# Transformer layer: linear attention, cross-attention with null key, expert-choice feed-forward

A Trainium2 kernel in raw Bass, and a series of changes to it. Each change is traced through the code, then its result is given.

`attention` runs one program per engine inside a block, each but GpSimd's, which only builds constants, looping over the batches and, for cross-attention, over groups of four heads. SP loads `xb`, the context rows and the group weights and stores `x1` and `xn`; the PE does transposes and matmuls into the PSUM tensors `wide`, `duo`, `pv_ps` and `misc`; ACT and the vector engine empty PSUM and do normalisation and softmax. Inside the block, the order between engines comes from hand-placed semaphores that only count up, so the waits carry thresholds such as `b * 3 + 2` or `t * 16 + 16`, and some semaphores get an initial credit by `sem_inc`. On the vector engine, `chain.link` makes the engine wait for its own instruction. `experts` then loads `h3_dram` and `out`, picks the rows for each expert, runs the feed-forward and adds the result to `x2`.

## The inputs

The reference program's inputs, by name, type and shape:

~~~text
x: float32 [4, 512, 256]
ctx_2048: float32 [4, 1601, 512]
L0_attn_gamma: float32 [1, 1, 256]
L0_attn_beta: float32 [1, 1, 256]
L0_attn_w_qkv: float32 [256, 384]
L0_attn_w_out: float32 [128, 256]
L0_attn_b_out: float32 [256]
L0_xattn_Wq: float32 [256, 1024]
L0_xattn_Wkv: float32 [512, 2048]
L0_xattn_null_kv: float32 [2, 64]
L0_xattn_Wout: float32 [1024, 256]
L0_xattn_ln_scale: float32 [256]
L0_xattn_ln_bias: float32 [256]
L0_ffn_Wr: float32 [256, 8]
L0_ffn_br: float32 [8]
L0_ffn_W_up: float32 [4, 256, 682]
L0_ffn_b_up: float32 [4, 682]
L0_ffn_W_down: float32 [8, 682, 256]
L0_ffn_b_down: float32 [8, 256]
~~~

## The kernel

This version passes the check below. Parts that the changes do not touch are left out, as marked.

~~~python
from contextlib import ExitStack
import concourse.bass as bass
from concourse import mybir
ALU = mybir.AluOpType
ACT = mybir.ActivationFunctionType
AX = mybir.AxisListType
F32 = mybir.dt.float32
F32R = mybir.dt.float32r
I32 = mybir.dt.int32
P = 128
def build(nc, A, out):
    x_h, ctx_h = A["x"], A["ctx_2048"]
    B, S, D = x_h.shape
    CTX_LEN, CTX_DIM = ctx_h.shape[1:]
    TT = S // P
    NT = B * TT
    DC = D // P
    CC = CTX_DIM // P
    HID = A["L0_attn_w_out"].shape[0]
    LHEAD = 32
    LHEADS = HID // LHEAD
    LSCALE = LHEAD ** -0.5
    INNER = A["L0_xattn_Wq"].shape[1]
    DH = A["L0_xattn_null_kv"].shape[1]
    HEADS = INNER // DH
    XSCALE = DH ** -0.5
    HG = 4
    GROUPS = HEADS // HG
    GW = HG * DH
    PAIRS = HG // 2
    KT = (CTX_LEN + 1 + P - 1) // P
    LASTC = CTX_LEN - (KT - 1) * P
    LASTK = LASTC + 1
    KB = 4
    KCOL = (CTX_LEN + 1 + 2 * KB - 1) // (2 * KB) * 2
    KPAD = KB * KCOL
    NULL_COL = CTX_LEN - (KB - 1) * KCOL
    assert DH == 64 and S == 512 and KPAD <= KT * P and HID == P
    EXPERTS, F, _ = A["L0_ffn_W_down"].shape
    NGROUP = A["L0_ffn_W_up"].shape[0]
    SHARE = EXPERTS // NGROUP
    CAP = B * S // EXPERTS
    FC = (F + P - 1) // P
    FL = F - (FC - 1) * P
    SC = CAP // P
    REP = P // EXPERTS
    assert REP == 16
    LN_EPS, X_EPS = 1e-5, 1e-6
    RING = 4
    SIMS = HG * KT
    with ExitStack() as whole:
        def sb(name, shape, dt=F32, scope=whole):
            return scope.enter_context(nc.sbuf_tensor(name, shape, dt))
        def sem(name):
            return whole.enter_context(nc.semaphore(name))
        wide = whole.enter_context(nc.psum_tensor("wide", [P, 4, 512], F32))
        duo = whole.enter_context(nc.psum_tensor("duo", [P, 2, 512], F32))
        pv_ps = whole.enter_context(nc.psum_tensor("pv_ps", [P, 512], F32))
        misc = whole.enter_context(nc.psum_tensor("misc", [P, 512], F32))
        ident = sb("ident", [P, P])
        ones_row = sb("ones_row", [1, P])
        h3_dram = nc.dram_tensor("h3_scratch", (NT * P, D), F32, kind="Internal").ap()
# ... lines 63 to 66 left out
    def __init__(self, eng, sem, rounds_before, per_round):
        self.eng, self.sem, self.n, self.base, self.per = eng, sem, 0, rounds_before, per_round
    def link(self, ins):
        self.n += 1
        ins.then_inc(self.sem, 1)
        self.eng.wait_ge(self.sem, self.base * self.per + self.n)
    def close(self):
        assert self.n == self.per, self.n
def rsqrt_steps(dve, chain, r, t, v, eps):
    chain.link(dve.tensor_scalar(v, v, eps, None, ALU.add))
    chain.link(dve.tensor_scalar(r.bitcast(I32), v.bitcast(I32), -0.5, 1597463007.0, ALU.mult, ALU.add))
    for _ in range(4):
        chain.link(dve.tensor_tensor(t, r, r, ALU.mult))
        chain.link(dve.scalar_tensor_tensor(out=t, in0=t, scalar=-0.5, in1=v, op0=ALU.mult, op1=ALU.mult))
        chain.link(dve.scalar_tensor_tensor(out=r, in0=t, scalar=1.5, in1=r, op0=ALU.add, op1=ALU.mult))
def attention(nc, A, out, c):
# ... lines 83 to 88 left out
    LSCALE, XSCALE, LN_EPS, X_EPS = c["LSCALE"], c["XSCALE"], c["LN_EPS"], c["X_EPS"]
    PR = HEADS // 2
    CRING = 4
    with ExitStack() as scope:
        def sb(name, shape, dt=F32):
            return scope.enter_context(nc.sbuf_tensor(name, shape, dt))
        def sem(name):
            return scope.enter_context(nc.semaphore(name))
        w_qkv = sb("w_qkv", [P, DC, 3 * HID])
        w_lout = sb("w_lout", [P, D])
        gamma = sb("gamma", [P, DC])
        beta = sb("beta", [P, DC])
        b_lout = sb("b_lout", [1, D])
        w_xout = sb("w_xout", [P, PR, D])
        ln_scale = sb("ln_scale", [P, D])
        ln_bias = sb("ln_bias", [P, D])
        w_r = sb("w_r", [P, DC, EXPERTS])
        b_r = sb("b_r", [1, EXPERTS])
        null_k = sb("null_k", [1, 2, DH])
        null_v = sb("null_v", [1, HG, DH])
        null_at_k = sb("null_at_k", [1, KCOL])
        null_at_v = sb("null_at_v", [1, LASTK])
        xb = sb("xb", [P, TT, D])
        xn0 = sb("xn0", [P, TT, D])
        xn = sb("xn", [P, TT, D])
        x1 = sb("x1", [P, TT, D])
        xT = sb("xT", [P, DC, S])
        stats = sb("stats", [P, TT, 6])
        mv = sb("mv", [P, TT, 2])
        rstd = sb("rstd", [P, TT])
        newton = sb("newton", [P, TT])
        kmax = sb("kmax", [P, 1])
        ksum = sb("ksum", [P, 1])
        ksum_r = sb("ksum_r", [P, 1])
        vl = sb("vl", [P, TT, HID])
        ekn = sb("ekn", [P, TT, HID])
        kv_bd = sb("kv_bd", [P, HID])
        ctx_in = sb("ctx_in", [P, CRING, CC * P])
        ctxT = sb("ctxT", [P, CC, KT * P])
        oT = sb("oT", [P, PR, S])
        lmax = sb("lmax", [P, TT])
        lexp = sb("lexp", [P, TT, EXPERTS])
        lsum = sb("lsum", [P, TT])
        wq = sb("wq", [P, DC, GW])
        wk = sb("wk", [P, CC, GW])
        wv = sb("wv", [P, CC, GW])
        q_hi = sb("q_hi", [P, HG, S], F32R)
        q_lo = sb("q_lo", [P, HG, S], F32R)
        k_hl = sb("k_hl", [P, HG, KPAD], F32R)
        k_h1 = sb("k_h1", [P, HG, KPAD], F32R)
        v_one = sb("v_one", [P, KT, PAIRS, 3, DH])
        probs = sb("probs", [P, RING, S])
        neg_max = sb("neg_max", [P, 2, TT])
        o_sb = sb("o_sb", [P, 2, S])
        o_rec = sb("o_rec", [P, S])
        ek, qT, loT = o_sb[:, 0, :], o_sb[:, 1, :], o_rec
        consts_ready = sem("consts_ready")
        pool_chain = sem("pool_chain")
        weights_in = sem("weights_in")
        x_in, ctx_in_s = sem("x_in"), [sem(f"ctx_in_{k}") for k in range(KT)]
        x_free = sem("x_free")
        wq_in, wk_in, wv_in = sem("wq_in"), sem("wk_in"), sem("wv_in")
        dve_batch, dve_item = sem("dve_batch"), sem("dve_item")
        act_batch = sem("act_batch")
        ctx_turned, ctx_kept = sem("ctx_turned"), sem("ctx_kept")
        ln_ready, turned, turn_kept = sem("ln_ready"), sem("turned"), sem("turn_kept")
        lin_proj, lin_kmax, lin_act, lin_v = sem("lin_proj"), sem("lin_kmax"), sem("lin_act"), sem("lin_v")
        ek_turned, ek_kept, lin_kv, lin_bd = sem("ek_turned"), sem("ek_kept"), sem("lin_kv"), sem("lin_bd")
        lin_o, lin_ok, lin_out = sem("lin_o"), sem("lin_ok"), sem("lin_out")
        q_made, q_rounded, q_split = sem("q_made"), sem("q_rounded"), sem("q_split")
        k_made, k_rounded, k_split = sem("k_made"), sem("k_rounded"), sem("k_split")
        v_made, v_kept = sem("v_made"), sem("v_kept")
        max_scores, max_taken, max_turned, max_row = (
            sem("max_scores"), sem("max_taken"), sem("max_turned"), sem("max_row"))
        scores_ready, probs_ready, probs_used = sem("scores_ready"), sem("probs_ready"), sem("probs_used")
        o_kept, o_normed = sem("o_kept"), sem("o_normed")
        x_out, x2_ready, h3_ready, rows_stored = sem("x_out"), sem("x2_ready"), sem("h3_ready"), sem("rows_stored")
        logits_ready, l_shift, l_exp = sem("logits_ready"), sem("l_shift"), sem("l_exp")
        block = scope.enter_context(nc.Block())
        @block.sync
        def _(sp):
            for dst, src in (
                (w_qkv[:, :, :], A["L0_attn_w_qkv"].rearrange("(c p) f -> p c f", p=P)),
                (w_lout[:, :], A["L0_attn_w_out"]),
                (b_lout[:, :], A["L0_attn_b_out"].rearrange("(a d) -> a d", a=1)),
                (w_xout[:, :, :], A["L0_xattn_Wout"].rearrange("(c p) f -> p c f", p=P)),
                (ln_scale[:, :], A["L0_xattn_ln_scale"].rearrange("(a d) -> a d", a=1).to_broadcast([P, D])),
                (ln_bias[:, :], A["L0_xattn_ln_bias"].rearrange("(a d) -> a d", a=1).to_broadcast([P, D])),
                (w_r[:, :, :], A["L0_ffn_Wr"].rearrange("(c p) f -> p c f", p=P)),
                (b_r[:, :], A["L0_ffn_br"].rearrange("(a d) -> a d", a=1)),
            ):
                sp.dma_start(dst, src).then_inc(weights_in, 16)
            for n in range(2):
                sp.dma_start(null_k[:, n, :], A["L0_xattn_null_kv"][0:1, :]).then_inc(weights_in, 16)
            for n in range(HG):
                sp.dma_start(null_v[:, n, :], A["L0_xattn_null_kv"][1:2, :]).then_inc(weights_in, 16)
            with nc.allow_non_contiguous_dma(reason="a column of the model dimension on partitions"):
                sp.dma_start(gamma[:, :], A["L0_attn_gamma"].rearrange("a b (c p) -> p (a b c)", p=P)).then_inc(weights_in, 16)
                sp.dma_start(beta[:, :], A["L0_attn_beta"].rearrange("a b (c p) -> p (a b c)", p=P)).then_inc(weights_in, 16)
            x_v = A["x"].rearrange("b (t p) d -> b p t d", p=P)
            sp.sem_inc(rows_stored, 1)
            with sp.Fori(0, B) as b:
                sp.wait_ge(x_free, b + 1)
                sp.dma_start(xb[:, :, :], x_v[bass.ds(b, 1)].rearrange("a p t d -> p (a t) d")).then_inc(x_in, 16)
                ctx_b = A["ctx_2048"][bass.ds(b, 1)].rearrange("a s d -> (a s) d")
                for k in range(KT):
                    sp.wait_ge(ctx_turned, b * KT + max(k - CRING + 1, 0) + CRING)
                    rows = P if k < KT - 1 else LASTC
                    sp.dma_start(ctx_in[0:rows, k % CRING, :], ctx_b[k * P:k * P + rows, :]).then_inc(ctx_in_s[k], 16)
                with sp.Fori(0, GROUPS) as g:
                    sp.wait_ge(v_made, (b * GROUPS + g + 1) * KT)
                    for dst, src, base, s in ((wq, "L0_xattn_Wq", 0, wq_in), (wk, "L0_xattn_Wkv", 0, wk_in),
                                              (wv, "L0_xattn_Wkv", INNER, wv_in)):
                        w = A[src].rearrange("(c p) f -> p c f", p=P)
                        sp.dma_start(dst[:, :, :], w[:, :, bass.ds(base + g * GW, GW)]).then_inc(s, 16)
                sp.wait_ge(x2_ready, b + 1)
                sp.dma_start(out.rearrange("b (t p) d -> b p t d", p=P)[bass.ds(b, 1)].rearrange("a p t d -> p (a t) d"),
                             x1[:, :, :]).then_inc(rows_stored, 16)
                sp.wait_ge(h3_ready, b + 1)
                sp.dma_start(h3_dram.rearrange("(b t p) d -> b p t d", p=P, t=TT)[bass.ds(b, 1)]
                             .rearrange("a p t d -> p (a t) d"), xn[:, :, :]).then_inc(rows_stored, 16)
            sp.wait_ge(rows_stored, B * 32 + 1)
        @block.gpsimd
        def _(pool):
            n = 0
            def link(ins):
                nonlocal n
                n += 1
                ins.then_inc(pool_chain, 1)
                pool.wait_ge(pool_chain, n)
            link(pool.memset(ident[:, :], 0.0))
            link(pool.affine_select(out=ident[:, :], in_=ident[:, :], compare_op=ALU.not_equal, fill=1.0, base=0,
                                    pattern=[[-1, P]], channel_multiplier=1))
            link(pool.memset(ones_row[:, :], 1.0))
            link(pool.memset(null_at_k[:, :], 0.0))
            link(pool.memset(null_at_k[:, NULL_COL:KCOL], 1.0))
            link(pool.memset(null_at_v[:, :], 0.0))
            link(pool.memset(null_at_v[:, LASTC:LASTK], 1.0))
            link(pool.memset(ctxT[:, :, CTX_LEN:KT * P], 0.0))
            link(pool.memset(kv_bd[:, :], 0.0))
            link(pool.memset(v_one[:, KT - 1, :, :, :], 0.0))
            link(pool.memset(v_one[:, 0:KT - 1, :, 1, :], 1.0))
            link(pool.memset(v_one[0:LASTK, KT - 1, :, 1, :], 1.0))
            link(pool.memset(q_lo[:, :, :].bitcast(F32), 0.0))
            link(pool.memset(k_h1[DH:P, :, :].bitcast(F32), 0.0))
            link(pool.memset(k_h1[DH:DH + 1, :, :].bitcast(F32), 1.0))
            pool.nop().then_inc(consts_ready, 1)
        @block.tensor
        def _(pe):
            pe.sem_inc(ctx_turned, CRING)
            pe.sem_inc(v_made, KT)
            pe.sem_inc(probs_used, RING)
            pe.wait_ge(consts_ready, 1)
            pe.wait_ge(weights_in, 16 * 16)
            def turn_rows(src, rows):
                for ck in range(DC):
                    for i in range(rows):
                        ins = pe.transpose(wide[:, ck, i * P:(i + 1) * P], src[:, i, ck * P:(ck + 1) * P], ident[:, :])
                ins.then_inc(turned, 1)
            with pe.Fori(0, B) as b:
                for k in range(KT):
                    rows = P if k < KT - 1 else LASTC
                    pe.wait_ge(ctx_in_s[k], b * 16 + 16)
                    if k >= 2:
                        pe.wait_ge(ctx_kept, b * KT + k - 1)
                    for ck in range(CC):
                        ins = pe.transpose(duo[:, k % 2, ck * P:ck * P + rows], ctx_in[0:rows, k % CRING, ck * P:(ck + 1) * P],
                                           ident[0:rows, 0:rows])
                    ins.then_inc(ctx_turned, 1)
                pe.wait_ge(ctx_kept, b * KT + KT)
                pe.wait_ge(ln_ready, b * 3 + 1)
                turn_rows(xn, TT)
                pe.wait_ge(turn_kept, b * 3 + 1)
                for n, bank in ((0, duo[:, 1, :]), (1, duo[:, 0, :])):
                    for ck in range(DC):
                        pe.matmul(bank, w_qkv[:, ck, n * HID:(n + 1) * HID], xT[:, ck, :],
                                  start=ck == 0, stop=ck == DC - 1)
                for i in range(TT):
                    for ck in range(DC):
                        ins = pe.matmul(wide[:, 2, i * HID:(i + 1) * HID], xT[:, ck, i * P:(i + 1) * P],
                                        w_qkv[:, ck, 2 * HID:3 * HID], start=ck == 0, stop=ck == DC - 1)
                ins.then_inc(lin_proj, 1)
                pe.wait_ge(lin_act, b * 2 + 1)
                for i in range(TT):
                    ins = pe.transpose(wide[:, 3, i * P:(i + 1) * P], ek[:, i * P:(i + 1) * P], ident[:, :])
                ins.then_inc(ek_turned, 1)
                pe.wait_ge(ek_kept, b + 1)
                pe.wait_ge(lin_v, b + 1)
                for i in range(TT):
                    ins = pe.matmul(misc[:, 0:HID], ekn[:, i, :], vl[:, i, :], start=i == 0, stop=i == TT - 1)
                ins.then_inc(lin_kv, 1)
                pe.wait_ge(lin_bd, b + 1)
                pe.wait_ge(lin_act, b * 2 + 2)
                pe.matmul(duo[:, 0, :], kv_bd[:, :], qT[:, :], start=True, stop=True).then_inc(lin_o, 1)
                pe.wait_ge(lin_ok, b + 1)
                for i in range(TT):
                    pe.matmul(wide[:, i, 0:D], loT[:, i * P:(i + 1) * P], w_lout[:, :], start=True, stop=False)
                    ins = pe.matmul(wide[:, i, 0:D], ones_row[:, :], b_lout[:, :], start=False, stop=True)
                ins.then_inc(lin_out, 1)
                pe.wait_ge(ln_ready, b * 3 + 2)
                turn_rows(xn, TT)
                with pe.Fori(0, GROUPS) as g:
                    t = b * GROUPS + g
                    pe.wait_ge(turn_kept, b * 3 + 2)
                    pe.wait_ge(wq_in, t * 16 + 16)
                    for p in range(PAIRS):
                        for ck in range(DC):
                            ins = pe.matmul(duo[:, p, :], wq[:, ck, p * P:(p + 1) * P], xT[:, ck, :],
                                            start=ck == 0, stop=ck == DC - 1)
                        ins.then_inc(q_made, 1)
                    pe.wait_ge(wk_in, t * 16 + 16)
                    for p in range(PAIRS):
                        for n in range(KB):
                            if p >= 1:
                                pe.wait_ge(k_split, t * PAIRS * KB + (p - 1) * KB + n + 1)
                                pe.wait_ge(k_rounded, t * PAIRS * KB + (p - 1) * KB + n + 1)
                            last = n == KB - 1
                            for ck in range(CC):
                                ins = pe.matmul(wide[:, n, 0:KCOL], wk[:, ck, p * P:(p + 1) * P],
                                                ctxT[:, ck, n * KCOL:(n + 1) * KCOL],
                                                start=ck == 0, stop=ck == CC - 1 and not last)
                            if last:
                                ins = pe.matmul(wide[:, n, 0:KCOL], null_k[:, :, :].rearrange("a n d -> a (n d)"),
                                                null_at_k[:, :], start=False, stop=True)
                            ins.then_inc(k_made, 1)
                    def values(k):
                        rows = P if k < KT - 1 else LASTK
                        if k < 2:
                            pe.wait_ge(q_rounded, t * PAIRS + k + 1)
                            pe.wait_ge(q_split, t * PAIRS + k + 1)
                        else:
                            pe.wait_ge(v_kept, t * KT + k - 1)
                        for ck in range(CC):
                            ins = pe.matmul(duo[0:rows, k % 2, 0:GW], ctxT[:, ck, k * P:k * P + rows], wv[:, ck, :],
                                            start=ck == 0, stop=ck == CC - 1 and k < KT - 1)
                        if k == KT - 1:
                            ins = pe.matmul(duo[0:rows, k % 2, 0:GW], null_at_v[:, :],
                                            null_v[:, :, :].rearrange("a n d -> a (n d)"), start=False, stop=True)
                        ins.then_inc(v_made, 1)
                    def scores_for_max(j, i):
                        if j or i:
                            pe.wait_ge(max_taken, t * HG * TT + j * TT + i)
                        for n in range(KB):
                            ins = pe.matmul(wide[:, n, 0:KCOL], q_hi[:, j, i * P:(i + 1) * P],
                                            k_hl[:, j, n * KCOL:(n + 1) * KCOL], start=True, stop=True)
                        ins.then_inc(max_scores, 1)
                    def turn_max(j):
                        pe.wait_ge(max_taken, t * HG * TT + (j + 1) * TT)
                        for i in range(TT):
                            ins = pe.transpose(misc[0:1, i * P:(i + 1) * P], neg_max[:, j % 2, i:i + 1], ident[:, :])
                        ins.then_inc(max_turned, 1)
                    def scores(j, k):
                        n = j * KT + k
                        rows = P if k < KT - 1 else LASTK
                        if k == 0:
                            pe.wait_ge(max_row, t * HG + j + 1)
                        pe.wait_ge(probs_ready, t * SIMS + n - 1) if n >= 2 else None
# ... lines 346 to 349 left out
                    def weigh(n):
                        j, k = divmod(n, KT)
                        pe.wait_ge(probs_ready, t * SIMS + n + 1)
                        if k == 0 and j >= 1:
                            pe.wait_ge(o_kept, t * HG + j)
                        pe.matmul(pv_ps[:, :], v_one[:, k, j // 2, j % 2:j % 2 + 2, :].rearrange("p n d -> p (n d)"), probs[:, n % RING, :], start=k == 0,
                                  stop=k == KT - 1).then_inc(probs_used, 1)
                    pe.wait_ge(wv_in, t * 16 + 16)
                    for k in range(KT):
                        values(k)
# ... lines 360 to 386 left out
                turn_rows(xn, TT)
                pe.wait_ge(turn_kept, b * 3 + 3)
                for i in range(TT):
                    for ck in range(DC):
# ... lines 391 to 397 left out
        def _(act):
            act.wait_ge(consts_ready, 1)
            act.wait_ge(weights_in, 16 * 16)
            with act.Fori(0, B) as b:
# ... lines 402 to 408 left out
                def keep_turned(n, affine):
                    act.wait_ge(turned, b * 3 + n + 1)
                    for ck in range(DC):
# ... lines 412 to 414 left out
                        else:
                            ins = act.activation(xT[:, ck, :], wide[:, ck, :], ACT.Copy)
                    ins.then_inc(turn_kept, 1)
                keep_turned(0, True)
                act.wait_ge(lin_kmax, b + 1)
# ... lines 420 to 438 left out
                        for m in range(KB):
                            act.wait_ge(k_made, t * PAIRS * KB + p * KB + m + 1)
                            for n in range(2):
                                j, rows = 2 * p + n, slice(n * DH, (n + 1) * DH)
                                for dst in (k_hl, k_h1):
                                    ins = act.activation(dst[0:DH, j, m * KCOL:(m + 1) * KCOL], wide[rows, m, 0:KCOL],
                                                         ACT.Copy)
                            ins.then_inc(k_rounded, 1)
                    for k in range(KT):
                        act.wait_ge(v_made, t * KT + k + 1 + KT)
                        rows = P if k < KT - 1 else LASTK
                        act.activation(v_one[0:rows, k, :, 0:3:2, :],
                                       duo[0:rows, k % 2, 0:GW].rearrange("p (h n d) -> p h n d", h=PAIRS, n=2),
                                       ACT.Copy).then_inc(v_kept, 1)
                    def keep_o(j):
                        act.wait_ge(probs_used, t * SIMS + (j + 1) * KT + RING)
                        act.wait_ge(o_normed, t * HG + j - 1) if j >= 2 else None
                        act.activation(o_sb[:, j % 2, :], pv_ps[:, :], ACT.Copy).then_inc(o_kept, 1)
                    for n in range(SIMS):
                        j, k = divmod(n, KT)
                        rows = P if k < KT - 1 else LASTK
                        act.wait_ge(scores_ready, t * SIMS + n + 1)
                        act.wait_ge(probs_used, t * SIMS + n + 1)
                        act.activation(probs[0:rows, n % RING, :], duo[0:rows, n % 2, :], ACT.Exp)\
                           .then_inc(probs_ready, 1)
                        if k == 2 and j >= 1:
                            keep_o(j - 1)
                    keep_o(HG - 1)
                    act.wait_ge(o_normed, (t + 1) * HG)
                keep_turned(2, False)
                act.wait_ge(l_shift, b + 1)
                act.activation(lexp[:, :, :], lexp[:, :, :], ACT.Exp).then_inc(l_exp, 1)
        @block.vector
        def _(dve):
            dve.sem_inc(x_free, 1)
            dve.memset(probs[:, :, :], 0.0).then_inc(act_batch, 1)
            dve.wait_ge(act_batch, 1)
            dve.wait_ge(weights_in, 16 * 16)
            dve.wait_ge(consts_ready, 1)
            with dve.Fori(0, B) as b:
                chain = Chain(dve, dve_batch, b, 93)
                for k in range(0, KT, 2):
                    dve.wait_ge(ctx_turned, b * KT + k + 1 + CRING)
                    if k:
                        dve.wait_ge(ctx_kept, b * KT + k)
                    rows = P if k < KT - 1 else LASTC
                    dve.tensor_copy(ctxT[:, :, k * P:k * P + rows],
                                    duo[:, 0, :].rearrange("p (c n) -> p c n", c=CC)[:, :, 0:rows])\
                       .then_inc(ctx_kept, 1)
                def moments(src, eps):
                    for i in range(TT):
                        ins = dve.bn_stats(stats[:, i, :], src(i))
                    chain.link(ins)
                    dve.memset(newton[:, :], 0.0)
                    for i in range(TT):
                        ins = dve.bn_aggr(mv[:, i, :], stats[:, i, :])
                    chain.link(ins)
                    rsqrt_steps(dve, chain, rstd[:, :], newton[:, :], mv[:, :, 1], eps)
                def normalise(dst, src):
                    for i in range(TT):
                        ins = dve.tensor_scalar(dst(i), src(i), mv[:, i, 0:1], rstd[:, i:i + 1], ALU.subtract, ALU.mult)
                    return ins
                def at(buf):
                    return lambda i: buf[:, i, :]
                dve.wait_ge(x_in, b * 16 + 16)
                moments(at(xb), LN_EPS)
                chain.link(normalise(at(xn0), at(xb)))
                moments(at(xn0), LN_EPS)
                dve.wait_ge(rows_stored, b * 32 + 1)
                normalise(at(xn), at(xn0)).then_inc(ln_ready, 1)
                dve.wait_ge(lin_proj, b + 1)
                dve.tensor_reduce(kmax[:, 0:1], duo[:, 0, :], AX.X, ALU.max, negate=True).then_inc(lin_kmax, 1)
                dve.tensor_copy(vl[:, :, :].rearrange("p t h -> p (t h)"), wide[:, 2, :]).then_inc(lin_v, 1)
                dve.wait_ge(lin_act, b * 2 + 1)
                chain.link(dve.reciprocal(ksum_r[:, :], ksum[:, :]))
                dve.wait_ge(lin_kv, b + 1)
                for h in range(LHEADS):
                    r = slice(h * LHEAD, (h + 1) * LHEAD)
                    ins = dve.tensor_scalar(kv_bd[r, r], misc[r, r], ksum_r[r, 0:1], None, ALU.mult)
                ins.then_inc(lin_bd, 1)
                dve.wait_ge(lin_out, b + 1)
                for i in range(TT):
                    ins = dve.tensor_tensor(x1[:, i, :], wide[:, i, 0:D], xn0[:, i, :], ALU.add)
                chain.link(ins)
                chain.link(dve.tensor_tensor(x1[:, :, :], x1[:, :, :], xb[:, :, :], ALU.add))
                dve.sem_inc(x_free, 1)
                moments(at(x1), LN_EPS)
                normalise(at(xn), at(x1)).then_inc(ln_ready, 1)
                with dve.Fori(0, GROUPS) as g:
                    t = b * GROUPS + g
                    for p in range(PAIRS):
                        dve.wait_ge(q_rounded, t * PAIRS + p + 1)
                        for n in range(2):
                            j, rows = 2 * p + n, slice(n * DH, (n + 1) * DH)
                            ins = dve.scalar_tensor_tensor(out=q_lo[0:DH, j, :], in0=duo[rows, p, :], scalar=XSCALE,
                                                           in1=q_hi[0:DH, j, :].bitcast(F32), op0=ALU.mult,
                                                           op1=ALU.subtract)
                        ins.then_inc(q_split, 1)
                    for p in range(PAIRS):
                        for m in range(KB):
                            dve.wait_ge(k_rounded, t * PAIRS * KB + p * KB + m + 1)
                            cols = slice(m * KCOL, (m + 1) * KCOL)
                            for n in range(2):
                                j, rows = 2 * p + n, slice(n * DH, (n + 1) * DH)
                                ins = dve.tensor_tensor(k_hl[DH:P, j, cols], wide[rows, m, 0:KCOL],
                                                        k_hl[0:DH, j, cols].bitcast(F32), ALU.subtract)
                            ins.then_inc(k_split, 1)
                    def norm(j):
                        dve.wait_ge(o_kept, t * HG + j + 1)
                        half, other = slice((j % 2) * DH, (j % 2 + 1) * DH), slice((1 - j % 2) * DH, (2 - j % 2) * DH)
                        dve.reciprocal(o_rec[half, :], o_sb[other, j % 2, :]).then_inc(dve_item, 1)
                        dve.wait_ge(dve_item, t * HG + j + 1)
                        dve.tensor_tensor(oT[half, bass.ds(g * PAIRS + j // 2, 1), :].rearrange("p a s -> p (a s)"),
                                          o_sb[half, j % 2, :], o_rec[half, :], ALU.mult).then_inc(o_normed, 1)
                    for j in range(HG):
                        for i in range(TT):
                            dve.wait_ge(max_scores, t * HG * TT + j * TT + i + 1)
                            dve.tensor_reduce(neg_max[:, j % 2, i:i + 1], wide[:, :, 0:KCOL], AX.XY, ALU.max,
                                              negate=True).then_inc(max_taken, 1)
                        dve.wait_ge(max_turned, t * HG + j + 1)
                        dve.tensor_copy(q_lo[DH:DH + 1, j, :], misc[0:1, :]).then_inc(max_row, 1)
                        if j >= 1:
# ... lines 561 to 571 left out
                chain.link(dve.tensor_tensor(x1[:, :, :], x1[:, :, :], xn[:, :, :], ALU.add))
                dve.sem_inc(x2_ready, 1)
                moments(at(x1), LN_EPS)
                ins = normalise(at(xn), at(x1))
                chain.link(ins)
                dve.sem_inc(ln_ready, 1)
                dve.sem_inc(h3_ready, 1)
                dve.wait_ge(logits_ready, b + 1)
                lg = misc[:, 0:TT * EXPERTS].rearrange("p (t e) -> p t e", e=EXPERTS)
# ... lines 581 to 592 left out
def experts(nc, A, out, c):
# ... lines 594 to 597 left out
    N = B * S
    SHIFTS = [28, 24, 20, 16, 12, 8, 4, 0]
    with ExitStack() as scope:
        def sb(name, shape, dt=F32):
            return scope.enter_context(nc.sbuf_tensor(name, shape, dt))
        def sem(name):
            return scope.enter_context(nc.semaphore(name))
# ... lines 605 to 643 left out
        TURNS = NT * SC // 4
        @block.sync
        def _(sp):
            sp.dma_start(h3[:, :, :], h3_dram.rearrange("(t p) d -> p t d", p=P)).then_inc(rows_in, 16)
            sp.dma_start(x2[:, :, :], out.rearrange("b (t p) d -> p (b t) d", p=P)).then_inc(rows_in, 16)
            with sp.Fori(0, EXPERTS) as e:
                sp.wait_ge(up_free, e + 1)
                up = A["L0_ffn_W_up"][bass.ds(e // SHARE, 1)].rearrange("a (c p) f -> p (a c) f", p=P)
                sp.dma_start(w_up[:, :, :], up).then_inc(up_in, 16)
                bu = A["L0_ffn_b_up"][bass.ds(e // SHARE, 1)]
                with nc.allow_non_contiguous_dma(reason="a column of the hidden dimension on partitions"):
                    sp.dma_start(b_up[:, 0:FC - 1], bu[:, 0:(FC - 1) * P].rearrange("a (c p) -> p (a c)", p=P))\
                      .then_inc(up_in, 16)
                    sp.dma_start(b_up[0:FL, FC - 1:FC], bu[:, (FC - 1) * P:F].rearrange("a p -> p a")).then_inc(up_in, 16)
                sp.wait_ge(dn_free, e + 1)
                dn = A["L0_ffn_W_down"][bass.ds(e, 1)].rearrange("a f d -> (a f) d")
                sp.dma_start(w_dn[:, 0:FC - 1, :], dn[0:(FC - 1) * P, :].rearrange("(c p) d -> p c d", p=P))\
                  .then_inc(dn_in, 16)
                sp.dma_start(w_dn[0:FL, FC - 1, :], dn[(FC - 1) * P:F, :]).then_inc(dn_in, 16)
                sp.dma_start(b_dn[:, :], A["L0_ffn_b_down"][bass.ds(e, 1)]).then_inc(dn_in, 16)
            sp.wait_ge(added, EXPERTS * NT)
            sp.dma_start(out.rearrange("b (t p) d -> p (b t) d", p=P), x2[:, :, :]).then_inc(stored, 16)
            sp.wait_ge(stored, 16)
        @block.gpsimd
        def _(pool):
            n = 0
            def link(ins):
                nonlocal n
                n += 1
                ins.then_inc(e_const, 1)
                pool.wait_ge(e_const, n)
            link(pool.memset(same[:, :, :], 1.0))
            link(pool.affine_select(out=same[:, :, :], in_=same[:, :, :], compare_op=ALU.is_ge, fill=0.0, base=0,
                                    pattern=[[-REP, EXPERTS], [0, REP]], channel_multiplier=1))
            link(pool.affine_select(out=same[:, :, :], in_=same[:, :, :], compare_op=ALU.is_ge, fill=0.0, base=REP - 1,
                                    pattern=[[REP, EXPERTS], [0, REP]], channel_multiplier=-1))
            link(pool.iota(slot_i[:, :], [[1, CAP]], base=0, channel_multiplier=0))
            link(pool.iota(digit[:, :], [[0, 1]], base=0, channel_multiplier=1))
            link(pool.memset(zeros[:, :], 0.0))
        CONSTS = 6
        @block.tensor
        def _(pe):
            pe.sem_inc(up_free, 1)
            pe.sem_inc(dn_free, 1)
            pe.wait_ge(e_const, CONSTS)
            pe.wait_ge(spread, 1)
# ... lines 690 to 703 left out
            with pe.Fori(0, EXPERTS) as e:
# ... lines 705 to 720 left out
                for f in range(FC):
                    M = P if f < FC - 1 else FL
# ... lines 723 to 729 left out
                pe.wait_ge(mid_ready, e * FC + FC)
                pe.sem_inc(up_free, 1)
                pe.wait_ge(dn_in, e * 48 + 48)
                for sc in range(SC):
                    for f in range(FC):
                        M = P if f < FC - 1 else FL
# ... lines 736 to 739 left out
                pe.wait_ge(made_ready, e + 1)
                pe.sem_inc(dn_free, 1)
                pe.wait_ge(pick_kept, (e + 1) * TURNS)
                for i in range(NT):
# ... lines 744 to 751 left out
        def _(act):
            act.wait_ge(gate_turned, 1)
            act.activation(gateT[:, :], wide[:, :, :].rearrange("p b n -> p (b n)"), ACT.Copy).then_inc(gate_kept, 1)
            with act.Fori(0, EXPERTS) as e:
                act.wait_ge(gathered, e + 1)
                act.activation(taken[:, :, :], wide[:, 0:DC, 0:CAP], ACT.Copy).then_inc(taken_kept, 1)
                for n in range(TURNS):
                    act.wait_ge(pick_turned, e * TURNS + n + 1)
                    sc, i = divmod(n * 4, NT)
                    act.activation(pickT[:, sc, i * P:(i + 4) * P], duo[:, n % 2, :], ACT.Copy).then_inc(pick_kept, 1)
                for f in range(FC):
                    M = P if f < FC - 1 else FL
                    act.wait_ge(up_done, e * FC + f + 1)
                    act.activation(mid[0:M, f, :], (pv_ps, misc)[f % 2][0:M, 0:CAP], ACT.Silu,
                                   bias=b_up[0:M, f:f + 1]).then_inc(mid_ready, 1)
                act.wait_ge(dn_done, e + 1)
                act.activation(made[:, :, :], wide[:, 2:2 + SC, 0:D], ACT.Copy).then_inc(made_ready, 1)
        @block.vector
        def _(dve):
            n = 0
            def link(ins):
                nonlocal n
                n += 1
                ins.then_inc(e_chain, 1)
                dve.wait_ge(e_chain, n)
            dve.wait_ge(e_const, CONSTS)
            for r in range(REP):
                ins = dve.tensor_copy(gate_rep[:, :, :, r], gate[:, :, :])
            ins.then_inc(spread, 1)
            link(dve.tensor_copy(slot_no[:, :], slot_i[:, :]))
            link(dve.tensor_single_scalar(digit[:, :], digit[:, :], REP - 1, ALU.bitwise_and))
            link(dve.memset(base[:, :], 0))
            dve.wait_ge(gate_kept, 1)
            for k, shift in enumerate(SHIFTS):
                fold = 2 if k == 0 else 0
                link(dve.tensor_scalar(tried[:, :], digit[:, :], fold, shift, ALU.logical_shift_right,
                                       ALU.logical_shift_left))
                link(dve.tensor_tensor(tried[:, :], tried[:, :], base[:, :], ALU.bitwise_or))
                link(dve.tensor_scalar(above[:, :], gateT[:, :], tried[:, 0:1].bitcast(F32), 0.0, ALU.is_ge, ALU.add,
                                       accum_out=count[:, :]))
                dve.tensor_single_scalar(enough[:, :], count[:, :], float(CAP), ALU.is_ge).then_inc(tried_count, 1)
                dve.wait_ge(tried_sum, k + 1)
                link(dve.tensor_scalar(step[:, :], misc[:, k:k + 1], 1.0 / (1 << fold), -1.0, ALU.mult, ALU.add))
                link(dve.tensor_single_scalar(step[:, :], step[:, :], shift, ALU.logical_shift_left))
                link(dve.tensor_tensor(base[:, :], base[:, :], step[:, :], ALU.bitwise_or))
            cut = base[:, 0:1].bitcast(F32)
            link(dve.tensor_scalar(above[:, :], gateT[:, :], cut, 0.0, ALU.is_gt, ALU.add, accum_out=count[:, :]))
            link(dve.tensor_scalar(count[:, :], count[:, :], -1.0, float(CAP), ALU.mult, ALU.add))
            link(dve.tensor_scalar(equal[:, :], gateT[:, :], cut, None, ALU.is_equal))
            link(dve.tensor_tensor_scan(run[:, :], equal[:, :], zeros[:, :], 0.0, ALU.add, ALU.add))
            link(dve.scalar_tensor_tensor(out=equal[:, :], in0=run[:, :], scalar=count[:, 0:1], in1=equal[:, :],
                                          op0=ALU.is_le, op1=ALU.mult))
            link(dve.tensor_tensor(above[:, :], above[:, :], equal[:, :], ALU.add))
            link(dve.tensor_tensor_scan(run[:, :], above[:, :], zeros[:, :], 0.0, ALU.add, ALU.add))
            link(dve.tensor_tensor(run[:, :], run[:, :], above[:, :], ALU.mult))
            dve.tensor_single_scalar(run[:, :], run[:, :], -1.0, ALU.add).then_inc(slots_known, 1)
            dve.wait_ge(slots_turned, 1)
            rows = wide[:, :, :].rearrange("p b (i e r) -> p (b i) e r", e=EXPERTS, r=REP)
            dve.tensor_copy(slot[:, :, :], rows[:, :, :, 0]).then_inc(slots_kept, 1)
            dve.wait_ge(slots_kept, 1)
            dve.wait_ge(rows_in, 32)
            with dve.Fori(0, EXPERTS) as e:
                for i in range(NT):
                    dve.tensor_scalar(pick[:, i, :], slot_no[:, :],
                                      slot[:, i, bass.ds(e, 1)], None,
                                      ALU.is_equal).then_inc(picked, 1)
                for i in range(NT):
                    dve.wait_ge(spread_back, e * NT + i + 1)
                    dve.scalar_tensor_tensor(out=x2[:, i, :], in0=duo[:, i % 2, 0:D],
                                             scalar=gate[:, i, bass.ds(e, 1)],
                                             in1=x2[:, i, :], op0=ALU.mult, op1=ALU.add).then_inc(added, 1)
_INS = ['x', 'ctx_2048', 'L0_attn_gamma', 'L0_attn_beta', 'L0_attn_w_qkv', 'L0_attn_w_out', 'L0_attn_b_out',
        'L0_xattn_Wq', 'L0_xattn_Wkv', 'L0_xattn_null_kv', 'L0_xattn_Wout', 'L0_xattn_ln_scale', 'L0_xattn_ln_bias',
        'L0_ffn_Wr', 'L0_ffn_br', 'L0_ffn_W_up', 'L0_ffn_b_up', 'L0_ffn_W_down', 'L0_ffn_b_down']
def kernel(**inputs):
# ... lines 827 to 832 left out
    for name in _INS:
        a = _np.ascontiguousarray(inputs[name])
        arrays[f"in_{name}_dram"] = a
        aps[name] = nc.dram_tensor(f"in_{name}_dram", a.shape, _mybir.dt.from_np(a.dtype), kind="ExternalInput").ap()
    shape = inputs["x"].shape
    res = nc.dram_tensor("out_0_dram", shape, _mybir.dt.float32, kind="ExternalOutput").ap()
# ... lines 839 to 842 left out
~~~

## The check

Each version is built for the chip and then run in the instruction-level simulator with its race detector on. The run must end, and the outputs must be finite and agree with the reference within bounds. A version can fail by a data race (a PSUM bank conflict among them), a semaphore race, a deadlock, NaN or inf, wrong values, a read of memory that it has not written, or a refusal by the build. The simulator fills memory that was never written with NaN and refuses most reads of bytes that still belong to an earlier tile.

## Change 1, to the kernel above

~~~diff
--- before.py
+++ after.py
@@ -186,7 +186,6 @@
                 sp.dma_start(gamma[:, :], A["L0_attn_gamma"].rearrange("a b (c p) -> p (a b c)", p=P)).then_inc(weights_in, 16)
                 sp.dma_start(beta[:, :], A["L0_attn_beta"].rearrange("a b (c p) -> p (a b c)", p=P)).then_inc(weights_in, 16)
             x_v = A["x"].rearrange("b (t p) d -> b p t d", p=P)
-            sp.sem_inc(rows_stored, 1)
             with sp.Fori(0, B) as b:
                 sp.wait_ge(x_free, b + 1)
                 sp.dma_start(xb[:, :, :], x_v[bass.ds(b, 1)].rearrange("a p t d -> p (a t) d")).then_inc(x_in, 16)
@@ -207,7 +206,7 @@
                 sp.wait_ge(h3_ready, b + 1)
                 sp.dma_start(h3_dram.rearrange("(b t p) d -> b p t d", p=P, t=TT)[bass.ds(b, 1)]
                              .rearrange("a p t d -> p (a t) d"), xn[:, :, :]).then_inc(rows_stored, 16)
-            sp.wait_ge(rows_stored, B * 32 + 1)
+            sp.wait_ge(rows_stored, B * 32)
         @block.gpsimd
         def _(pool):
             n = 0
@@ -287,9 +286,9 @@
                 ins.then_inc(lin_out, 1)
                 pe.wait_ge(ln_ready, b * 3 + 2)
                 turn_rows(xn, TT)
+                pe.wait_ge(turn_kept, b * 3 + 2)
                 with pe.Fori(0, GROUPS) as g:
                     t = b * GROUPS + g
-                    pe.wait_ge(turn_kept, b * 3 + 2)
                     pe.wait_ge(wq_in, t * 16 + 16)
                     for p in range(PAIRS):
                         for ck in range(DC):
@@ -504,7 +503,7 @@
                 moments(at(xb), LN_EPS)
                 chain.link(normalise(at(xn0), at(xb)))
                 moments(at(xn0), LN_EPS)
-                dve.wait_ge(rows_stored, b * 32 + 1)
+                dve.wait_ge(rows_stored, b * 32)
                 normalise(at(xn), at(xn0)).then_inc(ln_ready, 1)
                 dve.wait_ge(lin_proj, b + 1)
                 dve.tensor_reduce(kmax[:, 0:1], duo[:, 0, :], AX.X, ALU.max, negate=True).then_inc(lin_kmax, 1)
~~~

The change drops the initial `sp.sem_inc(rows_stored, 1)`, lowers both waits on `rows_stored` by one, and moves the PE's wait on `turn_kept` from inside the group loop to just before it. Two things are to be checked: whether each `rows_stored` wait still passes only after all earlier stores have landed, and whether one `turn_kept` wait per batch covers every group's reads of `xT` and writes to `wide`.

`rows_stored` is raised by two `sp.dma_start` calls per batch, the stores from `x1` and `xn`, 16 each, and now by nothing else printed. When the vector engine waits for `b * 32`, the stores of batch b are not yet issued: SP holds them behind `x2_ready` and `h3_ready` at `b + 1`, which that engine raises further down the same iteration. The count is then at most `b * 32`, so the wait needs all 32 increments of every earlier batch, and for b = 0 there are none. SP's closing wait asks for `B * 32`, again the whole sum.

The threshold `b * 3 + 2` does not contain `g`. At g = 0 the wait stands directly ahead of the `wq_in` wait in either position, after ACT has emptied `wide` into `xT`. On later trips the count cannot have fallen. `xT` is next rewritten by `keep_turned(2, False)`, which waits for `turned` at `b * 3 + 3`; the PE raises that in the `turn_rows` after the group loop. One wait therefore covers all groups.

Verdict: it passes the check.

Result: the version passed the check.

## Change 2, on top of change 1

~~~diff
--- before.py
+++ after.py
@@ -186,6 +186,7 @@
                 sp.dma_start(gamma[:, :], A["L0_attn_gamma"].rearrange("a b (c p) -> p (a b c)", p=P)).then_inc(weights_in, 16)
                 sp.dma_start(beta[:, :], A["L0_attn_beta"].rearrange("a b (c p) -> p (a b c)", p=P)).then_inc(weights_in, 16)
             x_v = A["x"].rearrange("b (t p) d -> b p t d", p=P)
+            sp.sem_inc(rows_stored, 1)
             with sp.Fori(0, B) as b:
                 sp.wait_ge(x_free, b + 1)
                 sp.dma_start(xb[:, :, :], x_v[bass.ds(b, 1)].rearrange("a p t d -> p (a t) d")).then_inc(x_in, 16)
@@ -488,7 +489,6 @@
                     for i in range(TT):
                         ins = dve.bn_stats(stats[:, i, :], src(i))
                     chain.link(ins)
-                    dve.memset(newton[:, :], 0.0)
                     for i in range(TT):
                         ins = dve.bn_aggr(mv[:, i, :], stats[:, i, :])
                     chain.link(ins)
~~~

The change restores `sp.sem_inc(rows_stored, 1)` while the waits stay at `b * 32` and `B * 32`, and removes the memset of `newton` from `moments`. Two things are to be checked: whether those waits on `rows_stored` pass only after every earlier store of `x1` and `xn` has landed, and whether `rsqrt_steps` writes all of `newton` before any instruction reads it.

`sp.sem_inc(rows_stored, 1)` runs once, and each batch adds 16 for the store from `x1` and 16 for the store from `xn`. The vector engine's `b * 32` is one below the possible `b * 32 + 1`, but it first waits for `x_in`, whose load SP issued behind those stores over the same 16 engines, each posting its increment after its earlier writes. SP's closing wait has no such cover. The full sum is `B * 32 + 1`, and it asks for `B * 32`. With all earlier stores in, the count is `(B - 1) * 32 + 1`, so 31 of the last 32 increments suffice. The page "DMA: Bandwidth & Descriptors" of the Trainium skill says that the engines finish independently and only the full 16 means all data landed. One engine's share of the last `x1` or `xn` store may be outstanding.

`newton` is `t` in `rsqrt_steps`: the linked `tensor_tensor(t, r, r, ALU.mult)` writes all of it before any read. That place holds; the closing wait on `rows_stored` is a semaphore race.

Verdict: it fails with a semaphore race.

Result: the version failed with a semaphore race.

~~~text
SemaphoreRace: SP (I-2463) waits for semaphore $160 rows_stored >= 128, which can be met part-way through SP (I-210) (incremented it to 113), SP (I-212) (incremented it to 129): on hardware the wait may pass before all of it has landed.
~~~

## Change 3, on top of change 1

~~~diff
--- before.py
+++ after.py
@@ -186,6 +186,7 @@
                 sp.dma_start(gamma[:, :], A["L0_attn_gamma"].rearrange("a b (c p) -> p (a b c)", p=P)).then_inc(weights_in, 16)
                 sp.dma_start(beta[:, :], A["L0_attn_beta"].rearrange("a b (c p) -> p (a b c)", p=P)).then_inc(weights_in, 16)
             x_v = A["x"].rearrange("b (t p) d -> b p t d", p=P)
+            sp.sem_inc(rows_stored, 1)
             with sp.Fori(0, B) as b:
                 sp.wait_ge(x_free, b + 1)
                 sp.dma_start(xb[:, :, :], x_v[bass.ds(b, 1)].rearrange("a p t d -> p (a t) d")).then_inc(x_in, 16)
@@ -286,9 +287,9 @@
                 ins.then_inc(lin_out, 1)
                 pe.wait_ge(ln_ready, b * 3 + 2)
                 turn_rows(xn, TT)
-                pe.wait_ge(turn_kept, b * 3 + 2)
                 with pe.Fori(0, GROUPS) as g:
                     t = b * GROUPS + g
+                    pe.wait_ge(turn_kept, b * 3 + 2)
                     pe.wait_ge(wq_in, t * 16 + 16)
                     for p in range(PAIRS):
                         for ck in range(DC):
~~~

The change restores `sp.sem_inc(rows_stored, 1)` while the waits stay at `b * 32` and `B * 32`, and moves the PE's `turn_kept` wait into the group loop. Two things are to be checked: whether the `rows_stored` waits pass only after every earlier store of `x1` and `xn` has landed, and whether the `turn_kept` wait precedes every group's reads of `xT` and writes to `wide`.

Each batch raises `rows_stored` by 16 in the store from `x1` and by 16 in the store from `xn`, on top of the 1 from `sp.sem_inc`. For the vector engine's wait at `b * 32` the missing increment does no harm: `x_in` was awaited earlier in the same iteration, and that load follows both stores of the batch before on SP's queue and uses the same 16 engines, whose semaphore writes land after their earlier data.

After the last batch SP issues no further transfer; it goes straight to `sp.wait_ge(rows_stored, B * 32)`. The sum of all increments is `B * 32 + 1`. The credit of 1 stands in for one engine's completion, so the wait can pass while one of the 16 engines of the last `xn` store has not landed its rows. `experts` loads both `out` and `h3_dram`, so missing rows matter.

The `turn_kept` wait is the first PE instruction in the group body, before every read of `xT` and write of `wide`, and its threshold `b * 3 + 2` is independent of `g`. That place holds; SP's closing wait races.

Verdict: it fails with a semaphore race.

Result: the version failed with a semaphore race.

~~~text
SemaphoreRace: SP (I-2468) waits for semaphore $160 rows_stored >= 128, which can be met part-way through SP (I-210) (incremented it to 113), SP (I-212) (incremented it to 129): on hardware the wait may pass before all of it has landed.
~~~

## Change 4, to the kernel above

~~~diff
--- before.py
+++ after.py
@@ -147,7 +147,7 @@
         weights_in = sem("weights_in")
         x_in, ctx_in_s = sem("x_in"), [sem(f"ctx_in_{k}") for k in range(KT)]
         x_free = sem("x_free")
-        wq_in, wk_in, wv_in = sem("wq_in"), sem("wk_in"), sem("wv_in")
+        wq_in, wk_in, wv_in, w_free = sem("wq_in"), sem("wk_in"), sem("wv_in"), sem("w_free")
         dve_batch, dve_item = sem("dve_batch"), sem("dve_item")
         act_batch = sem("act_batch")
         ctx_turned, ctx_kept = sem("ctx_turned"), sem("ctx_kept")
@@ -287,9 +287,9 @@
                 ins.then_inc(lin_out, 1)
                 pe.wait_ge(ln_ready, b * 3 + 2)
                 turn_rows(xn, TT)
+                pe.wait_ge(turn_kept, b * 3 + 2)
                 with pe.Fori(0, GROUPS) as g:
                     t = b * GROUPS + g
-                    pe.wait_ge(turn_kept, b * 3 + 2)
                     pe.wait_ge(wq_in, t * 16 + 16)
                     for p in range(PAIRS):
                         for ck in range(DC):
~~~

The change allocates one more semaphore, `w_free`, that nothing shown uses, and moves the PE's wait on `turn_kept` from inside the group loop to just before it. Two things are to be checked: whether one `turn_kept` wait per batch covers every group's reads of `xT` and writes to `wide`, and whether the reloads of `wq`, `wk` and `wv` are ordered after their last readers without `w_free`.

`turn_kept` is compared with `b * 3 + 2`, a number without `g`. At g = 0 nothing but the loop entry lies between the new position and the old one, so the first read of `xT` and the first key matmul into `wide` still follow ACT's copies. Later trips would test a count that never falls. `xT` changes again only in `keep_turned(2, False)`, behind `turned` at `b * 3 + 3`, which the PE raises by the `turn_rows` after the group loop. One wait per batch covers every group.

SP loads `wq`, `wk` and `wv` for group t = `b * GROUPS + g` after `v_made` reaches `(t + 1) * KT`. `pe.sem_inc(v_made, KT)` supplies KT, and each group adds KT, one per `values(k)`. Group t cannot add early, since its `values` wait for `wv_in` at `t * 16 + 16`. The threshold therefore means that all `values` of group t - 1 are done. Matmuls complete in program order, so the earlier query and key matmuls have also finished with `wq` and `wk`. `w_free` has no part in this order.

Verdict: it passes the check.

Result: the version passed the check.

## Change 5, to the kernel above

~~~diff
--- before.py
+++ after.py
@@ -504,7 +504,7 @@
                 moments(at(xb), LN_EPS)
                 chain.link(normalise(at(xn0), at(xb)))
                 moments(at(xn0), LN_EPS)
-                dve.wait_ge(rows_stored, b * 32 + 1)
+                dve.wait_ge(rows_stored, b * 32)
                 normalise(at(xn), at(xn0)).then_inc(ln_ready, 1)
                 dve.wait_ge(lin_proj, b + 1)
                 dve.tensor_reduce(kmax[:, 0:1], duo[:, 0, :], AX.X, ALU.max, negate=True).then_inc(lin_kmax, 1)
~~~

The change lowers the vector engine's wait on `rows_stored` from `b * 32 + 1` to `b * 32` and leaves the initial `sp.sem_inc(rows_stored, 1)` in place. Two things are to be checked: whether that wait passes only after the previous batch's store from `xn` has fully landed, and whether the previous batch's store from `x1` has finished before the residual additions rewrite `x1`.

`rows_stored` holds 1 from `sp.sem_inc` and gains at most 32 from each of the b earlier batches, so `b * 32` can be met with one increment missing. Before `moments(at(xb), LN_EPS)`, however, the vector engine has waited for `x_in` at `b * 16 + 16`. SP issues that load of `xb` after both stores of batch b - 1, on the same queue, and the following load is held by `x_free`, so the threshold is the full count. All three transfers have 128 partitions outermost and use all 16 engines. The page "DMA: Bandwidth & Descriptors" of the Trainium skill says that an engine's semaphore increment lands only after every earlier write from that engine. Full `x_in` thus means that the store from `xn` has landed.

The store from `x1` is issued before the one from `xn`, so the same `x_in` count covers it. The residual additions into `x1` stand later in the vector engine's program, behind `lin_out`. SP's closing wait still asks for `B * 32 + 1`, the whole sum.

Verdict: it passes the check.

Result: the version passed the check.

## Change 6, on top of change 5

~~~diff
--- before.py
+++ after.py
@@ -489,7 +489,6 @@
                     for i in range(TT):
                         ins = dve.bn_stats(stats[:, i, :], src(i))
                     chain.link(ins)
-                    dve.memset(newton[:, :], 0.0)
                     for i in range(TT):
                         ins = dve.bn_aggr(mv[:, i, :], stats[:, i, :])
                     chain.link(ins)
~~~

The change removes the memset of `newton` that `moments` issues between the linked `bn_stats` and the `bn_aggr` instructions. Two things are to be checked: whether `rsqrt_steps` writes every column of `newton` before any instruction reads it, and whether `chain.link` alone orders the `bn_aggr` reads of `stats` after all the `bn_stats` writes.

`moments` passes `newton[:, :]` to `rsqrt_steps` as `t`. The first two steps there touch only `v` and `r`. Then `tensor_tensor(t, r, r, ALU.mult)` writes `t` over its full shape `[P, TT]`, and `chain.link` waits for it before `scalar_tensor_tensor` reads `in0=t`. The other printed uses of `newton` are its allocation and the removed line. Every column is written before it is read, so nothing depends on the zeros.

With S = 512, TT is 4: four `bn_stats` write `stats`, and `chain.link(ins)` puts its increment on the fourth and waits for it before the first `bn_aggr`. The queue is strict FIFO, so the first three precede the fourth. The page "VectorE: DVE Perf Modes" of the Trainium skill names a semaphore wait, or one intervening Vector instruction, as what removes a stale same-engine read; the wait covers the fourth write, and both cover the rest. The memset stood after that wait and ordered nothing. It was never linked, so the chain's count of 93 per batch is unchanged.

Verdict: it passes the check.

Result: the version passed the check.
